# A change to a kernel

A Trainium2 kernel in Tile for eight cores. Each change is traced through the code before it is run; then its result is given, and at the end why.

## The inputs

From the reference program:

~~~python
kernel_name = 'mk_perceiver_d1_seqx_r4_ab7ae9'
~~~

The reference program's inputs, by name, type and shape, before any split over the cores:

~~~text
x: bfloat16 [1, 128, 256]
ctx_1024: bfloat16 [1, 12544, 256]
L0_xattn_W: bfloat16 [256, 256]
L0_xattn_b: bfloat16 [256]
L0_attn_proj_w: bfloat16 [256, 768]
L0_attn_proj_b: bfloat16 [768]
L0_attn_filter_time: bfloat16 [2, 1, 512, 256]
L0_ffn_norm_g: bfloat16 [256]
L0_ffn_norm_b: bfloat16 [256]
L0_ffn_slot_g: bfloat16 [256]
L0_ffn_slot_b: bfloat16 [256]
L0_ffn_scale: bfloat16 [1]
L0_ffn_slot_embeds: bfloat16 [16, 64, 256]
L0_ffn_Wg: bfloat16 [16, 256, 512]
L0_ffn_bg: bfloat16 [16, 512]
L0_ffn_Wu: bfloat16 [16, 256, 512]
L0_ffn_bu: bfloat16 [16, 512]
L0_ffn_Wd: bfloat16 [16, 512, 256]
L0_ffn_bd: bfloat16 [16, 256]
~~~

## The kernel

This version passes the check below.

~~~python
import numpy as np
import ml_dtypes
import concourse.bass as bass
from concourse import masks, mybir
BF = mybir.dt.bfloat16
F32 = mybir.dt.float32
AF = mybir.ActivationFunctionType
OP = mybir.AluOpType
AX = mybir.AxisListType
ALL = ("core_a", "core_b", "hbm")
EPS = 1e-5
KP = 112
GROUPS = ((4,), (3, 4), (3,))
def input_shard_spec():
    return {
        "ctx_1024": (None, ALL, None),
        "L0_attn_filter_time": (None, None, None, ALL),
        "L0_ffn_slot_embeds": (ALL, None, None),
        "L0_ffn_Wg": (ALL, None, None),
        "L0_ffn_bg": (ALL, None),
        "L0_ffn_Wu": (ALL, None, None),
        "L0_ffn_bu": (ALL, None),
        "L0_ffn_Wd": (ALL, None, None),
        "L0_ffn_bd": (ALL, None),
    }
def _constants():
    l = np.arange(128)
    th = np.pi * np.outer(l, 2 * l + 1) / 256.0
    fwd = np.concatenate([np.cos(th), -np.sin(th), np.sin(th)], 1)
    inv = np.concatenate([np.cos(th).T, -np.sin(th).T], 1) / 128.0
    sel = (l[:, None] % 16 == np.arange(16)[None, :]).astype(np.float64)
    pick8 = np.zeros((8, 512))
    for k in range(8):
        pick8[k, 64 * k : 64 * k + 64] = 1
    pick2 = np.zeros((8, 128))
    pick2[0, :64] = 1
    pick2[1, 64:] = 1
    a = np.concatenate([fwd, inv, sel], 1)
    b = np.concatenate([pick8, pick2], 1)
    return a.astype(ml_dtypes.bfloat16), b.astype(ml_dtypes.bfloat16)
def kernel(tc, ins, outs):
    nc = tc.nc
    out = outs[0]
    ctxd = ins["ctx_1024"]
    ca, cb = _constants()
    ctab = nc.inline_tensor(ca, name="ctab")
    btab = nc.inline_tensor(cb, name="btab")
    E = mybir.EngineType
    with (
        tc.sbuf_pool(name="sb", bufs=1) as sb,
        tc.psum_pool(name="pt", bufs=2) as pt,
        tc.psum_pool(name="pss", bufs=4) as pss,
        tc.psum_pool(name="po", bufs=2) as po,
    ):
        cnt = [0]
        def S(shape, dt=BF, nm="t"):
            cnt[0] += 1
            return sb.tile(shape, dt, name=f"{nm}{cnt[0]}")
        def PT():
            return pt.tile([128, 512], F32, name="ptb")
        def PS():
            return pss.tile([128, 512], F32, name="psb")
        def PO():
            return po.tile([128, 512], F32, name="pob")
        mm = nc.tensor.matmul
        V = nc.vector
        A = nc.scalar
        gmx = S([128, 8], F32, "gmx")
        orecv = S([128, 257], BF, "orecv")
        x1 = S([128, 256], BF, "x1")
        hyr = S([128, 8, 32], BF, "hyr")
        cst9 = S([128, 9, 2], F32, "cst")
        cst = cst9[:, 0:8, :]
        etr = S([128, 8, 128], BF, "etr")
        eor = [S([128, 8, 128], BF, "eor") for _ in range(2)]
        with (
            tc.collective(
                replica_groups=[list(range(8))],
                shared_outs=[gmx[:], orecv[:], x1[:], hyr[:], cst, etr[:], eor[0][:], eor[1][:]],
                sems=8,
            ) as cc,
            tc.manual_schedule(engines={E.PE, E.DVE, E.Activation, E.SP}),
        ):
            sems = list(cc.sems)
            def send(k, dst, src, **pat):
                inc = cc.remote_dma_broadcast_einops(dst, src, remote_sem=sems[k], **pat)
                cc.wait_inc(sems[k], inc, acquire=[dst])
            x = S([128, 256], BF, "x")
            nc.sync.dma_start(out=x[:], in_=ins["x"][0])
            W = S([128, 2, 256], BF, "W")
            A.dma_start(out=W[:], in_=ins["L0_xattn_W"][:].rearrange("(h p) d -> p h d", p=128))
            xb = S([128, 2], BF, "xb")
            with nc.allow_non_contiguous_dma(reason="per-channel vectors, one element per partition"):
                A.dma_start(out=xb[:], in_=ins["L0_xattn_b"][:].rearrange("(h p) -> p h", p=128))
            A.preload_act_table_set("natural_log_exp_and_others")
            ident32 = S([128, 128], F32, "id32")
            masks.make_identity(nc, ident32[:])
            zt = S([128, 512], BF, "zt")
            V.memset(zt[:], 0.0)
            ctx = []
            csrc = ctxd[0].rearrange("(p j) d -> p j d", p=KP)
            j0 = 0
            se = S([128, 256], BF, "se")
            for ci, n in enumerate(sum(GROUPS, ())):
                t = S([KP, n, 258], BF, "ctx")
                nc.sync.dma_start(out=t[:, :, 0:256], in_=csrc[:, j0 : j0 + n, :])
                nc.gpsimd.memset(t[:, :, 256:258], 1.0)
                ctx.append((t, n))
                j0 += n
                if ci == 1:
                    nc.sync.dma_start(out=se[:], in_=ins["L0_ffn_slot_embeds"][:].rearrange("e s d -> (e s) d"))
            pid = nc.gpsimd.partition_id()
            wp = S([128, 2, 3, 32], BF, "wp")
            for h in range(2):
                nc.gpsimd.dma_start(
                    out=wp[:, h, :, :],
                    in_=ins["L0_attn_proj_w"].rearrange("(h p) (t c) -> h p t c", p=128, t=3)[h, :, :, bass.ds(pid * 32, 32)],
                )
            pb = S([1, 3, 32], BF, "pb")
            nc.gpsimd.dma_start(
                out=pb[:], in_=ins["L0_attn_proj_b"][:].unsqueeze(0).rearrange("a (t c) -> a t c", t=3)[:, :, bass.ds(pid * 32, 32)]
            )
            xr = S([16, 256], BF, "xr")
            nc.gpsimd.dma_start(out=xr[:], in_=ins["x"][0][bass.ds(pid * 16, 16), :])
            C = S([128, 656], BF, "C")
            nc.sync.dma_start(out=C[:], in_=ctab[:, :])
            fwd = C[:, 0:256]
            sin = C[:, 256:384]
            inv = C[:, 384:640]
            sel = C[:, 640:656]
            filt = S([128, 2, 32], BF, "filt")
            nc.sync.dma_start(out=filt[:], in_=ins["L0_attn_filter_time"][:, 0, 0:128, :].rearrange("s l c -> l s c"))
            Wg = S([128, 2, 2, 512], BF, "Wg")
            Wu = S([128, 2, 2, 512], BF, "Wu")
            Wd = S([128, 2, 4, 256], BF, "Wd")
            for e in range(2):
                nc.sync.dma_start(out=Wg[:, e], in_=ins["L0_ffn_Wg"][e].rearrange("(h p) f -> p h f", p=128))
            for e in range(2):
                nc.sync.dma_start(out=Wu[:, e], in_=ins["L0_ffn_Wu"][e].rearrange("(h p) f -> p h f", p=128))
            vcols = S([128, 8], BF, "vcols")
            scol = S([128, 1], BF, "scol")
            with nc.allow_non_contiguous_dma(reason="per-channel vectors, one element per partition"):
                for i, nm in enumerate(("L0_ffn_norm_g", "L0_ffn_norm_b", "L0_ffn_slot_g", "L0_ffn_slot_b")):
                    nc.sync.dma_start(out=vcols[:, 2 * i : 2 * i + 2], in_=ins[nm][:].rearrange("(h p) -> p h", p=128))
                nc.sync.dma_start(out=scol[:], in_=ins["L0_ffn_scale"][:].unsqueeze(0).partition_broadcast(128))
            B = S([8, 640], BF, "B")
            pick8 = B[:, 0:512]
            pick2 = B[:, 512:640]
            nc.sync.dma_start(out=B[:], in_=btab[:, :])
            bgt = S([8, 128], BF, "bg")
            nc.sync.dma_start(out=bgt[:], in_=ins["L0_ffn_bg"][:].rearrange("e (c f) -> (e c) f", f=128))
            but = S([8, 128], BF, "bu")
            nc.sync.dma_start(out=but[:], in_=ins["L0_ffn_bu"][:].rearrange("e (c f) -> (e c) f", f=128))
            bdt = S([2, 256], BF, "bd")
            nc.sync.dma_start(out=bdt[:], in_=ins["L0_ffn_bd"][:, :])
            def ln_stats(src, n, eps, mulv):
                st = S([n, 6], F32, "st")
                V.bn_stats(out=st[:], in_=src)
                mv = S([n, 2], F32, "mv")
                V.bn_aggr(out=mv[:], in_=st[:])
                lg = S([n, 1], F32, "lg")
                A.activation(out=lg[:], in_=mv[:, 1:2], func=AF.Ln, bias=eps[0:n, :], scale=mulv)
                rs = S([n, 1], F32, "rs")
                A.activation(out=rs[:], in_=lg[:], func=AF.Exp, scale=-0.5)
                return mv, rs
            def normalize(dst, src, mv, rs):
                V.tensor_scalar(out=dst, in0=src, scalar1=mv[:, 0:1], scalar2=rs[:, 0:1], op0=OP.subtract, op1=OP.mult)
            def transposed(src):
                p = PT()
                pb_ = p[:].bitcast(BF)
                for h in range(2):
                    nc.tensor.transpose(out=pb_[:, h * 128 : h * 128 + 128], in_=src[:, h * 128 : h * 128 + 128], identity=ident[:])
                return pb_
            def spin(cols, alloc=PT):
                p = alloc()
                for c in cols:
                    mm(p[:, 0:c], lhsT=zt[:, 0:128], rhs=zt[:, 0:c], start=True, stop=True)
            ident = S([128, 128], BF, "ident")
            eps1 = S([128, 1], F32, "eps1")
            V.memset(eps1[:], EPS)
            eps2 = S([128, 1], F32, "eps2")
            V.memset(eps2[:], EPS * EPS)
            on1 = S([128, 128], BF, "on1")
            V.memset(on1[:], 1.0)
            o256 = S([128, 128], BF, "o256")
            V.memset(o256[:], 1.0 / 256)
            spin([512] * 5 + [256], PO)
            mv, rs = ln_stats(x[:], 128, eps1, 1.0)
            V.tensor_copy(out=ident[:], in_=ident32[:])
            Msb = S([128, 2, 2, 128], BF, "M")
            mps = [PS(), PS()]
            for h1 in range(2):
                for h in range(2):
                    mm(mps[h1][:, 0:256], lhsT=W[:, h, h1 * 128 : h1 * 128 + 128], rhs=W[:, h, :], start=h == 0, stop=h == 1)
            A.copy(out=Msb[:, 0], in_=mps[0][:, 0:256].rearrange("d (p e) -> d e p", e=2))
            xn = S([128, 256], BF, "xn")
            normalize(xn[:], x[:], mv, rs)
            A.copy(out=Msb[:, 1], in_=mps[1][:, 0:256].rearrange("d (p e) -> d e p", e=2))
            bwp = PO()
            bw = S([128, 2], F32, "bw")
            def ctx_t(i, copy):
                t, n = ctx[i]
                tp = PT()
                for j in range(n):
                    nc.tensor.transpose(out=tp[:, j * KP : (j + 1) * KP], in_=t[:, j, 0:256].bitcast(F32), identity=ident32[0:KP, 0:KP])
                cT = S([128, n * KP], F32, "cT")
                copy(out=cT[:], in_=tp[:, 0 : n * KP])
                return cT[:].bitcast(BF).rearrange("p (k e) -> p e k", e=2)
            xtp = transposed(xn)
            xnT = S([128, 2, 128], BF, "xnT")
            V.tensor_copy(out=xnT[:], in_=xtp[:, 0:256])
            sst = S([128, 6], F32, "sst")
            V.bn_stats(out=sst[:], in_=se[:])
            smv = S([128, 2], F32, "smv")
            V.bn_aggr(out=smv[:], in_=sst[:])
            c0 = ctx_t(0, A.copy)
            for e in range(2):
                for h in range(2):
                    mm(bwp[:, e : e + 1], lhsT=W[:, h, :].rearrange("k (p e) -> k e p", e=2)[:, e, :], rhs=xb[:, h : h + 1], start=h == 0, stop=h == 1)
            V.tensor_copy(out=bw[:], in_=bwp[:, 0:2])
            qps = PO()
            for e in range(2):
                for h in range(2):
                    mm(qps[:, e * 128 : e * 128 + 128], lhsT=Msb[:, h, e, :], rhs=xnT[:, h, :], start=h == 0, stop=h == 1)
            qT = S([128, 2, 128], BF, "qT")
            V.tensor_scalar(out=qT[:, 0], in0=qps[:, 0:128], scalar1=bw[:, 0:1], scalar2=None, op0=OP.add)
            V.tensor_scalar(out=qT[:, 1], in0=qps[:, 128:256], scalar1=bw[:, 1:2], scalar2=None, op0=OP.add)
            c1 = ctx_t(1, A.copy)
            nm = S([128, 3], F32, "nm")
            mx = S([128, 4], F32, "mx")
            GRP = [0, 1, 1, 2]
            def score(i, cTb):
                n = ctx[i][1]
                sp = PS()
                for e in range(2):
                    mm(sp[:, 0 : n * KP], lhsT=qT[:, e, :], rhs=cTb[:, e, :], start=e == 0, stop=e == 1)
                return sp
            def rowmax(i, sp):
                V.reduce_max(out=mx[:, i : i + 1], in_=sp[:, 0 : ctx[i][1] * KP], axis=AX.X)
            def probs(i, sp):
                n = ctx[i][1]
                P = S([128, n * KP], BF, "P")
                A.activation(out=P[:], in_=sp[:, 0 : n * KP], func=AF.Exp, bias=nm[:, GRP[i] : GRP[i] + 1], scale=1.0)
                return P
            def p_t(i, P, copy):
                n = ctx[i][1]
                pp = PT()
                ppb = pp[:].bitcast(BF)
                for j in range(n):
                    nc.tensor.transpose(out=ppb[0:KP, j * 128 : j * 128 + 128], in_=P[:, j * KP : (j + 1) * KP], identity=ident[:])
                PTs = S([KP, n * 128], BF, "PT")
                copy(out=PTs[:], in_=ppb[0:KP, 0 : n * 128])
                return PTs
            def pv(i, PTs, o):
                t, n = ctx[i]
                for j in range(n):
                    mm(o[:, 0:257], lhsT=PTs[:, j * 128 : j * 128 + 128], rhs=t[:, j, 0:257], start=i != 2 and j == 0, stop=i != 1 and j == n - 1)
            c2 = ctx_t(2, A.copy)
            s0 = score(0, c0)
            V.tensor_reduce(out=nm[:, 0:1], in_=s0[:, 0 : 4 * KP], axis=AX.X, op=OP.max, negate=True)
            c3 = ctx_t(3, A.copy)
            s1 = score(1, c1)
            rowmax(1, s1)
            P0 = probs(0, s0)
            s2 = score(2, c2)
            rowmax(2, s2)
            V.tensor_reduce(out=nm[:, 1:2], in_=mx[:, 1:3], axis=AX.X, op=OP.max, negate=True)
            s3 = score(3, c3)
            V.tensor_reduce(out=nm[:, 2:3], in_=s3[:, 0 : 3 * KP], axis=AX.X, op=OP.max, negate=True)
            P1 = probs(1, s1)
            P2 = probs(2, s2)
            P3 = probs(3, s3)
            T0 = p_t(0, P0, V.tensor_copy)
            nml = S([128, 1], F32, "nml")
            V.tensor_reduce(out=nml[:], in_=nm[:], axis=AX.X, op=OP.min)
            send(0, gmx[:], nml[:], repeat="R p c -> S p (R c)")
            OA = PO()
            OB = PO()
            OC = PS()
            T1 = p_t(1, P1, V.tensor_copy)
            pv(0, T0, OA)
            T2 = p_t(2, P2, V.tensor_copy)
            pv(1, T1, OB)
            ng = S([128, 1], F32, "ng")
            V.tensor_reduce(out=ng[:], in_=gmx[:], axis=AX.X, op=OP.min)
            T3 = p_t(3, P3, V.tensor_copy)
            pv(2, T2, OB)
            pv(3, T3, OC)
            eg = S([128, 3], F32, "eg")
            A.activation(out=eg[:], in_=nm[:], func=AF.Exp, bias=ng[:], scale=-1.0)
            otmp = S([128, 257], F32, "otmp")
            A.activation(out=otmp[:], in_=OA[:, 0:257], func=AF.Copy, scale=eg[:, 0:1])
            otm2 = S([128, 257], F32, "otm2")
            V.scalar_tensor_tensor(out=otm2[:], in0=OB[:, 0:257], scalar=eg[:, 1:2], in1=otmp[:], op0=OP.mult, op1=OP.add)
            osend = S([128, 257], BF, "osend")
            V.scalar_tensor_tensor(out=osend[:], in0=OC[:, 0:257], scalar=eg[:, 2:3], in1=otm2[:], op0=OP.mult, op1=OP.add)
            send(1, orecv[:], osend[:], rearrange="R (S p) f -> S (R p) f")
            cols = S([128, 8], F32, "cols")
            V.tensor_copy(out=cols[:], in_=vcols[:])
            sc32 = S([128, 1], F32, "sc32")
            V.tensor_copy(out=sc32[:], in_=scol[:])
            sgs = S([128, 4], F32, "sgs")
            V.tensor_scalar(out=sgs[:], in0=cols[:, 4:8], scalar1=sc32[:], scalar2=None, op0=OP.mult)
            fps = PO()
            for k, lh in enumerate((fwd[:, 0:128], sin, fwd[:, 128:256], fwd[:, 0:128])):
                mm(fps[:, k * 64 : k * 64 + 64], lhsT=lh, rhs=filt[:].rearrange("p s c -> p (s c)"), start=True, stop=True)
            wmp = PO()
            for h in range(2):
                mm(wmp[:, 0:96], lhsT=o256[:], rhs=wp[:, h].rearrange("p t c -> p (t c)"), start=h == 0, stop=h == 1)
            F4 = S([128, 4, 2, 32], F32, "F4")
            A.copy(out=F4[:], in_=fps[:, 0:256])
            w2 = S([128, 2, 96], BF, "w2")
            V.tensor_tensor(out=w2[:], in0=wp[:].rearrange("p h t c -> p h (t c)"), in1=wmp[:, 0:96].unsqueeze(1).to_broadcast([128, 2, 96]), op=OP.subtract)
            slg = S([128, 1], F32, "slg")
            A.activation(out=slg[:], in_=smv[:, 1:2], func=AF.Ln, bias=eps1[:], scale=1.0)
            srs = S([128, 1], F32, "srs")
            A.activation(out=srs[:], in_=slg[:], func=AF.Exp, scale=-0.5)
            sn = S([128, 256], BF, "sn")
            normalize(sn[:], se[:], smv, srs)
            pbp = PO()
            mm(pbp[:, 0:96], lhsT=on1[0:1, :], rhs=pb[:].rearrange("a t c -> a (t c)"), start=True, stop=True)
            pbB = S([128, 96], F32, "pbB")
            A.copy(out=pbB[:], in_=pbp[:, 0:96])
            gps = [PS(), PS()]
            ups = [PS(), PS()]
            def seed(dst, bt):
                for e in range(2):
                    mm(dst[e][:, 0:256], lhsT=bt[:], rhs=pick8[:, e * 256 : e * 256 + 256], start=True, stop=False, skip_group_check=True)
            def seed_b(dst, w):
                for e in range(2):
                    for c in range(4):
                        for h in range(2):
                            mm(
                                dst[e][:, c * 64 : c * 64 + 64],
                                lhsT=w[:, e, h, c * 128 : c * 128 + 128],
                                rhs=vcols[:, 2 + h : 3 + h].to_broadcast([128, 64]),
                                start=False,
                                stop=False,
                                skip_group_check=True,
                            )
            seed(gps, bgt)
            spin([512, 512, 256])
            rps = PT()
            mm(rps[0:16, 0:257], lhsT=sel, rhs=orecv[:], start=True, stop=True)
            stp = transposed(sn)
            seed(ups, but)
            seed_b(gps, Wg)
            spin([512, 512])
            rz = S([16, 1], F32, "rz")
            V.reciprocal(out=rz[:], in_=rps[0:16, 256:257])
            x1s = S([16, 256], BF, "x1s")
            V.scalar_tensor_tensor(out=x1s[:], in0=rps[0:16, 0:256], scalar=rz[:], in1=xr[:], op0=OP.mult, op1=OP.add)
            send(2, x1[:], x1s[:], repeat="R p f -> S (R p) f")
            seP = S([128, 2, 128], BF, "seP")
            seG = S([128, 2, 128], BF, "seG")
            for h in range(2):
                V.tensor_scalar(
                    out=seP[:, h], in0=stp[:, h * 128 : h * 128 + 128], scalar1=sgs[:, h : h + 1], scalar2=sgs[:, 2 + h : 3 + h], op0=OP.mult, op1=OP.add
                )
                A.activation(out=seG[:, h], in_=seP[:, h], func=AF.Copy, scale=cols[:, h : h + 1])
            xp = transposed(x1)
            x1T = S([128, 2, 128], BF, "x1T")
            A.copy(out=x1T[:], in_=xp[:, 0:256])
            spin([512, 384])
            V.memset(Wd[:, :, 0, 0:1], 0.0)
            for e in range(2):
                nc.sync.dma_start(out=Wd[:, e], in_=ins["L0_ffn_Wd"][e].rearrange("(c p) o -> p c o", p=128))
            mv, rs = ln_stats(x1[:], 128, eps1, 1.0)
            pps = PO()
            for h in range(2):
                mm(pps[:, 0:96], lhsT=x1T[:, h, :], rhs=w2[:, h], start=h == 0, stop=h == 1)
            spin([512, 512])
            v = S([128, 32], BF, "v0")
            V.scalar_tensor_tensor(out=v[:], in0=pps[:, 0:32], scalar=rs[:], in1=pbB[:, 0:32], op0=OP.mult, op1=OP.add)
            pg = S([128, 64], F32, "pg")
            V.scalar_tensor_tensor(out=pg[:], in0=pps[:, 32:96], scalar=rs[:], in1=pbB[:, 32:96], op0=OP.mult, op1=OP.add)
            for s in range(2):
                vp = PT()
                for q in range(2):
                    mm(vp[:, q * 32 : q * 32 + 32], lhsT=fwd[:, q * 128 : q * 128 + 128], rhs=v[:], start=True, stop=True)
                spin([384])
                pr = S([128, 2, 2, 32], BF, "pr")
                V.tensor_tensor(
                    out=pr[:],
                    in0=vp[:, 0:64].rearrange("p (b c) -> p b c", b=2).unsqueeze(1).to_broadcast([128, 2, 2, 32]),
                    in1=F4[:, :, s, :].rearrange("p (a b) c -> p a b c", a=2),
                    op=OP.mult,
                )
                yp = PO()
                for q in range(4):
                    mm(yp[:, 0:32], lhsT=inv[:, (q // 2) * 128 : (q // 2) * 128 + 128], rhs=pr[:, q // 2, q % 2, :], start=q == 0, stop=q == 3)
                if s == 0:
                    spin([384])
                v = S([128, 32], BF, "v")
                V.tensor_tensor(out=v[:], in0=yp[:, 0:32], in1=pg[:, s * 32 : s * 32 + 32], op=OP.mult)
            send(3, hyr[:], v[:], repeat="R p f -> S p R f")
            smp = PO()
            for h in range(2):
                mm(smp[:, 0:128], lhsT=o256[:], rhs=seG[:, h], start=h == 0, stop=h == 1)
            seC = S([128, 2, 128], BF, "seC")
            V.tensor_tensor(out=seC[:], in0=seG[:], in1=smp[:, 0:128].unsqueeze(1).to_broadcast([128, 2, 128]), op=OP.subtract)
            bsp = PT()
            for h in range(2):
                mm(bsp[:, 0:128], lhsT=vcols[:, 2 + h : 3 + h].to_broadcast([128, 128]), rhs=seP[:, h], start=h == 0, stop=h == 1)
            bse = S([128, 128], F32, "bse")
            A.copy(out=bse[:], in_=bsp[:, 0:128])
            seed_b(ups, Wu)
            spin([512])
            x2 = S([128, 256], BF, "x2")
            V.tensor_tensor(out=x2[:], in0=x1[:], in1=hyr[:].rearrange("p r c -> p (r c)"), op=OP.add)
            xp = transposed(x2)
            x2T = S([128, 2, 128], BF, "x2T")
            A.copy(out=x2T[:], in_=xp[:, 0:256])
            spin([512, 256])
            mv, rs = ln_stats(x2[:], 128, eps2, 1.0 + EPS)
            lps = PO()
            for h in range(2):
                mm(lps[:, 0:128], lhsT=x2T[:, h], rhs=seC[:, h], start=h == 0, stop=h == 1)
            spin([512, 512])
            L = S([128, 128], F32, "L")
            V.scalar_tensor_tensor(out=L[:], in0=lps[:, 0:128], scalar=rs[:], in1=bse[:], op0=OP.mult, op1=OP.add)
            lsn = PO()
            nc.tensor.transpose(out=lsn[:, 0:128], in_=L[:], identity=ident32[:])
            spin([512, 512, 384])
            gn = S([128, 256], BF, "gn")
            normalize(gn[:], x2[:], mv, rs)
            ndm = S([128, 1], F32, "ndm")
            V.tensor_reduce(out=ndm[:], in_=lsn[:, 0:128], axis=AX.X, op=OP.max, negate=True)
            D = S([128, 128], BF, "D")
            dz = S([128, 1], F32, "dz")
            A.activation(out=D[:], in_=lsn[:, 0:128], func=AF.Exp, bias=ndm[:], scale=1.0, accum_out=dz[:])
            cs = cst9[:, 8, :]
            V.tensor_reduce(out=cs[:, 0:1], in_=L[:], axis=AX.X, op=OP.max, negate=True)
            Ew = S([128, 128], BF, "Ew")
            A.activation(out=Ew[:], in_=L[:], func=AF.Exp, bias=cs[:, 0:1], scale=1.0, accum_out=cs[:, 1:2])
            send(4, cst, cs, repeat="R p f -> S p R f")
            gw = S([128, 1], F32, "gw")
            A.activation(out=gw[:], in_=cs[:, 1:2], func=AF.Gelu)
            dtp = PT()
            dtb = dtp[:].bitcast(BF)
            nc.tensor.transpose(out=dtb[:, 0:128], in_=D[:], identity=ident[:])
            spin([512], PO)
            rdz = S([128, 1], F32, "rdz")
            V.reciprocal(out=rdz[:], in_=dz[:])
            dg = S([128, 128], BF, "dg")
            V.tensor_scalar(out=dg[:], in0=ident[:], scalar1=rdz[:], scalar2=None, op0=OP.mult)
            dT = S([128, 128], BF, "dT")
            V.tensor_copy(out=dT[:], in_=dtb[:, 0:128])
            slp = PT()
            zp = PO()
            mm(zp[:, 0:128], lhsT=on1[:], rhs=dg[:], start=True, stop=True)
            for h in range(2):
                mm(slp[:, h * 128 : h * 128 + 128], lhsT=gn[:, h * 128 : h * 128 + 128], rhs=dT[:], start=True, stop=True)
            rz2 = S([128, 128], F32, "rz2")
            V.tensor_copy(out=rz2[:], in_=zp[:, 0:128])
            spin([512, 512], PO)
            sT = S([128, 2, 128], BF, "sT")
            for h in range(2):
                V.scalar_tensor_tensor(out=sT[:, h], in0=slp[:, h * 128 : h * 128 + 128], scalar=cols[:, h : h + 1], in1=rz2[:], op0=OP.mult, op1=OP.mult)
            def proj(dst, w, e, h):
                for c in range(4):
                    mm(
                        dst[e][:, c * 64 : c * 64 + 64],
                        lhsT=w[:, e, h, c * 128 : c * 128 + 128],
                        rhs=sT[:, h, e * 64 : e * 64 + 64],
                        start=False,
                        stop=h == 1,
                        skip_group_check=True,
                    )
            proj(gps, Wg, 0, 0)
            proj(gps, Wg, 1, 0)
            proj(gps, Wg, 0, 1)
            proj(ups, Wu, 0, 0)
            proj(ups, Wu, 0, 1)
            proj(gps, Wg, 1, 1)
            proj(ups, Wu, 1, 0)
            proj(ups, Wu, 1, 1)
            spin([512, 512])
            ngc = S([128, 1], F32, "ngc")
            V.tensor_reduce(out=ngc[:], in_=cst9[:, :, 0], axis=AX.X, op=OP.min)
            dlt = S([128, 9], F32, "dlt")
            V.tensor_scalar(out=dlt[:], in0=cst9[:, :, 0], scalar1=ngc[:], scalar2=None, op0=OP.subtract)
            th = S([128, 9], F32, "th")
            A.activation(out=th[:], in_=dlt[:], func=AF.Tanh, scale=0.5)
            th1 = S([128, 9], F32, "th1")
            V.tensor_scalar(out=th1[:], in0=th[:], scalar1=0.5, scalar2=0.5, op0=OP.mult, op1=OP.add)
            ga = S([128, 512], BF, "ga")
            hh = S([128, 512], BF, "hh")
            for e in range(2):
                A.activation(out=ga[:, e * 256 : e * 256 + 256], in_=gps[e][:, 0:256], func=AF.Gelu)
            V.tensor_tensor(out=hh[:, 0:256], in0=ups[0][:, 0:256], in1=ga[:, 0:256], op=OP.mult)
            rth = S([128, 9], F32, "rth")
            V.reciprocal(out=rth[:], in_=th1[:])
            V.tensor_tensor(out=hh[:, 256:512], in0=ups[1][:, 0:256], in1=ga[:, 256:512], op=OP.mult)
            wz = S([128, 9], F32, "wz")
            V.scalar_tensor_tensor(out=wz[:], in0=rth[:], scalar=-1.0, in1=cst9[:, :, 1], op0=OP.add, op1=OP.mult)
            zz = S([128, 1], F32, "zz")
            V.reduce_sum(out=zz[:], in_=wz[:, 0:8], axis=AX.X)
            ex = S([128, 1], F32, "ex")
            V.tensor_scalar(out=ex[:], in0=rth[:, 8:9], scalar1=-1.0, scalar2=None, op0=OP.add)
            rzz = S([128, 1], F32, "rzz")
            V.reciprocal(out=rzz[:], in_=zz[:])
            cg = S([128, 128], BF, "cg")
            V.tensor_scalar(out=cg[:], in0=ident[:], scalar1=ex[:], scalar2=rzz[:], op0=OP.mult, op1=OP.mult)
            etp = PT()
            mm(etp[:, 0:128], lhsT=Ew[:], rhs=cg[:], start=True, stop=True)
            eT = S([128, 128], BF, "eT")
            A.copy(out=eT[:], in_=etp[:, 0:128])
            send(5, etr[:], eT[:], repeat="R p f -> S p R f")
            dps = [PO(), PO()]
            for q in range(2):
                mm(dps[q][:, 0:128], lhsT=pick2[0:2, :], rhs=bdt[:, q * 128 : q * 128 + 128], start=True, stop=False, skip_group_check=True)
            for e, q in ((0, 0), (1, 0), (0, 1), (1, 1)):
                for c in range(4):
                    k = e * 4 + c
                    mm(
                        dps[q][e * 64 : e * 64 + 64, 0:128],
                        lhsT=hh[:, k * 64 : k * 64 + 64],
                        rhs=Wd[:, e, c, q * 128 : q * 128 + 128],
                        start=False,
                        stop=c == 3,
                        skip_group_check=True,
                    )
                if e == 1:
                    eo = S([128, 128], BF, "eo")
                    V.tensor_copy(out=eo[:], in_=dps[q][:, 0:128])
                    send(6 + q, eor[q][:], eo[:], repeat="R p f -> S p R f")
            fin = S([128, 256], BF, "fin")
            for q in range(2):
                fp = PT()
                for k in range(8):
                    mm(fp[:, 0:128], lhsT=etr[:, k, :], rhs=eor[q][:, k, :], start=k == 0, stop=k == 7)
                osl = slice(q * 128, q * 128 + 128)
                V.tensor_tensor(out=fin[:, osl], in0=fp[:, 0:128], in1=x2[:, osl], op=OP.add)
            nc.sync.dma_start(out=out[0], in_=fin[:])
~~~

## The check

Each version is built for the chip and then run in the instruction-level simulator with its race detector on. The run must end, and the outputs must be finite and agree with the reference within bounds. A version can fail by a data race, a semaphore race, a deadlock, NaN or inf, wrong values, a read of memory that it has not written, or a refusal by the build. The simulator fills memory that was never written with NaN and refuses most reads of bytes that still belong to an earlier tile. Tile gives a tile its slot at its first write; tiles of one tag take their slots in the order in which the code first writes them, while other ready work may be reordered; a deadlock over slots is found when the kernel is built.

## Change 1, to the kernel above

~~~diff
--- before.py
+++ after.py
@@ -1,7 +1,8 @@
 import numpy as np
 import ml_dtypes
 import concourse.bass as bass
-from concourse import masks, mybir
+from concourse import libnrt, masks, mybir
+from concourse.replica_groups import get_dma_mask_from_physical, logical_to_physical_core_id
 BF = mybir.dt.bfloat16
 F32 = mybir.dt.float32
 AF = mybir.ActivationFunctionType
@@ -506,8 +507,8 @@
             mm(etp[:, 0:128], lhsT=Ew[:], rhs=cg[:], start=True, stop=True)
             eT = S([128, 128], BF, "eT")
             A.copy(out=eT[:], in_=etp[:, 0:128])
-            send(5, etr[:], eT[:], repeat="R p f -> S p R f")
             dps = [PO(), PO()]
+            eos = [S([128, 128], BF, "eo") for _ in range(2)]
             for q in range(2):
                 mm(dps[q][:, 0:128], lhsT=pick2[0:2, :], rhs=bdt[:, q * 128 : q * 128 + 128], start=True, stop=False, skip_group_check=True)
             for e, q in ((0, 0), (1, 0), (0, 1), (1, 1)):
@@ -522,9 +523,28 @@
                         skip_group_check=True,
                     )
                 if e == 1:
-                    eo = S([128, 128], BF, "eo")
+                    eo = eos[q]
                     V.tensor_copy(out=eo[:], in_=dps[q][:, 0:128])
-                    send(6 + q, eor[q][:], eo[:], repeat="R p f -> S p R f")
+            parts = ((etr, eT, 5), (eor[0], eos[0], 6), (eor[1], eos[1], 7))
+            for arm in tc.SwitchCoreId([E.Pool], n=512):
+                me = int(arm) % 128
+                rank = arm.logical % 8
+                base = arm.logical - rank
+                peers = [logical_to_physical_core_id(base + r, arm.node_id_4) for r in range(8)]
+                to = libnrt.PhysicalAddress.from_phys(peers[0], node_id=arm.node_id_4)
+                for dst, src, k in parts:
+                    cc.remote_dma(
+                        dst[:, rank, :],
+                        src[:],
+                        remote_sem=sems[k],
+                        pid=to.pnc,
+                        routing_id=to.rid,
+                        dma_engine_mask=get_dma_mask_from_physical(me, peers[0]),
+                    )
+                if rank == 0:
+                    for dst, src, k in parts:
+                        inc = sum(bin(get_dma_mask_from_physical(p, peers[0])).count("1") for p in peers)
+                        cc.wait_inc(sems[k], inc, acquire=[dst[:]])
             fin = S([128, 256], BF, "fin")
             for q in range(2):
                 fp = PT()
~~~

### Trace

1. Hunks in the diff's order.
- Imports: adds `libnrt`, `get_dma_mask_from_physical` and `logical_to_physical_core_id`. No memory is touched.
- After `A.copy(out=eT[:], ...)`: removes `send(5, etr[:], eT[:], ...)`, that is, a broadcast to eight cores with semaphore 5 and the wait that acquires `etr`.
- Before the bias matmuls: `eos = [S([128, 128], BF, "eo") ...]`, two bf16 tiles of 256 bytes per partition.
- In the down-projection loop: `eo = eos[q]`, and `send(6 + q, eor[q][:], eo[:], ...)` is removed with its wait.
- After the loop: `tc.SwitchCoreId([E.Pool], n=512)`. Each arm issues three `cc.remote_dma` to `peers[0]` with semaphores 5, 6 and 7. Three `cc.wait_inc` calls exist only under `if rank == 0`.

2. Space and slots. The earlier code called `S([128, 128], BF, "eo")` once for q=0 and once for q=1, with a numbered name each time. The new list makes the same two tiles under distinct names. A slot is taken at the first write, which is still `V.tensor_copy(out=eo[:], in_=dps[q][:, 0:128])`. SBUF growth is zero. The PSUM tags keep their order: `dps` takes two "pob" tiles, and the final `fp` tiles come from "ptb" after `etp`. The two `dps` banks are each read once by VectorE, and no new "pob" tile is requested before those reads. This place closes.

3. Sources of the new transfers. `parts = ((etr, eT, 5), (eor[0], eos[0], 6), (eor[1], eos[1], 7))`. `eT` is written in full, [128,128], by `A.copy`. `eos[0]` is written at (e,q)=(1,0) and `eos[1]` at (1,1). The transfers are traced after all three writes, so each read has a writer under that name, and Tile supplies the cross-engine semaphores. None of the three sources is rewritten later, so a slow outgoing read meets no overwrite.

4. Addresses at the destination. For rank r the destination is `dst[:, rank, :]`, shape [128,128], out of [128,8,128]. Rank 0 fills block 0, rank 3 block 3, rank 7 block 7. The eight writes into the target core are disjoint and together cover all 1024 columns. The old pattern `"R p f -> S p R f"` put sender R in the same block, so the layout matches the matmuls that read `etr[:, k, :]` and `eor[q][:, k, :]`.

5. Which core is the target? `base = arm.logical - rank` and `peers = [...]` for r in 0..7, but `to = libnrt.PhysicalAddress.from_phys(peers[0], ...)` is fixed. There is no loop over `peers` around `cc.remote_dma`. For arm rank 0 the target is rank 0 itself; for rank 3 it is rank 0; for rank 7 it is rank 0. Each core therefore issues three transfers instead of three broadcasts, and only rank 0 receives. Ranks 1 to 7 receive nothing in `etr`, `eor[0]` or `eor[1]`.

6. Semaphore counts on rank 0. `inc` sums the set bits of the eight senders' masks, the same masks that each sender passes as `dma_engine_mask`. The Trainium skill states that each participating engine's last descriptor posts a +1 after that engine's data, and that only the full count means that all data landed. The sum over all eight senders is consistent with that, provided the helper counts one per engine in the mask; its body is left out. Semaphores 5, 6 and 7 each serve one buffer, so no other transfer can fill a count. A wait met early is not shown by these lines, and neither is a hang.

7. Does rank 0's PE wait for the data? `cc.wait_inc(sems[k], inc, acquire=[dst[:]])` names `etr`, `eor[0]` and `eor[1]` in the rank 0 arm, ahead of the `fin` loop. The acquire ties the later matmul reads to that wait. On rank 0 the reads are covered.

8. Ranks 1 to 7: does a wait or another writer cover the reads? The removed sends each carried `cc.wait_inc(sems[k], inc, acquire=[dst])` on every core. The replacement is skipped when `rank != 0`. Absence of a wait also means absence of a hang, so these cores go straight on.

9. Search for another writer of `etr` and `eor`. They are allocated as `etr = S([128, 8, 128], BF, "etr")` and `eor = [S(...) for _ in range(2)]`. No memset touches them; the memsets are on `zt`, the ctx columns, `eps1`, `eps2`, `on1`, `o256` and `Wd`. The names are numbered in a pool with `bufs=1`, so no earlier tile's bytes lie under them. On ranks 1 to 7 the local block is not written either: the core's own part goes to rank 0 only. All 1024 columns of each of the three tiles are unwritten there.

10. Are those bytes read on ranks 1 to 7? The `fin` loop stands outside the switch. For q=0, k=0, `mm(fp[:, 0:128], lhsT=etr[:, 0, :], rhs=eor[0][:, 0, :], start=True, ...)` reads two unwritten blocks; k=3 reads blocks 3; k=7 reads blocks 7 with stop. For q=1 it is the same with `eor[1]`. Nothing in the loop depends on rank. The fill is NaN, so every product is NaN and `fp[:, 0:128]` is NaN in all columns.

11. Where the NaN goes. `V.tensor_tensor(out=fin[:, osl], in0=fp[:, 0:128], in1=x2[:, osl], op=OP.add)` keeps it, for q=0 columns 0..127 and for q=1 columns 128..255. `nc.sync.dma_start(out=out[0], in_=fin[:])` also stands outside the switch, so seven cores write an output that is entirely NaN. Rank 0 writes a correct `fin`. Whether only rank 0's output is compared is not in the printed lines; even then the NaN arises on the way on the other seven.

12. Remaining places. The transfers are issued from Pool and move SBUF to SBUF in one dtype, with no PSUM operand, so GpSimd's lack of PSUM access is not engaged. The switch builds 512 arms; whether that form is accepted inside the collective rests on unseen builder code. Two cores writing one destination block was considered in step 4 and does not occur.

13. Weighing. The gather itself is coherent for rank 0. The fault certain on every schedule is that ranks 1 to 7 multiply `etr` and `eor` blocks that no instruction wrote. The likely first sign is NaN from the final matmuls into `fin` and `out`; a direct report of an unwritten read is the near alternative. A pass would need the check to look at rank 0 alone and to ignore NaN elsewhere. The forecast is a failure by NaN.

Verdict before the run: it produces NaN or inf (chance of passing: 17 in 100).

### Result

The version read memory that it had not written, or went out of bounds.

~~~text
concourse.bass_interp.WorkerFailure: Worker process crashed during simulation: 2 (exit code 1), 3 (exit code 1), 4 (exit code 1), 5 (exit code 1), 6 (exit code 1), 7 (exit code 1), 8 (exit code 1)
Worker 2 raised RuntimeError: Attempt to read data for sbuf tensor etr6_111 (id: 11) accessed memory that's uninitialized
(The other workers' errors are in this exception's `raised`, and on stderr.)
~~~

## Why change 1 failed

Another version passed the same check. Against the failing version:

~~~diff
--- before.py
+++ after.py
@@ -74,6 +74,8 @@
         cst = cst9[:, 0:8, :]
         etr = S([128, 8, 128], BF, "etr")
         eor = [S([128, 8, 128], BF, "eor") for _ in range(2)]
+        for t in (etr, *eor):
+            nc.gpsimd.memset(t[:].rearrange("p r f -> p (r f)").bitcast(F32), 0.0)
         with (
             tc.collective(
                 replica_groups=[list(range(8))],
~~~

The message names `etr6`, the sixth tile from `S`: gmx, orecv, x1, hyr, cst, etr. In every arm the target is `to = libnrt.PhysicalAddress.from_phys(peers[0], ...)`, so `cc.remote_dma(dst[:, rank, :], ...)` writes `etr` and both `eor` only on rank 0. On ranks 1 to 7 nothing writes them. The only reads of `etr` are `lhsT=etr[:, k, :]` in the `fin` loop outside the switch, so such a read is the one refused. Seven of eight workers, 2 to 8, fail, which fits ranks 1 to 7.

The rank 0 `cc.wait_inc` does not protect the others: a read after the join waits for the largest announced count, but the join pads the other arms up to it, with no data behind the padding. In the kernel before change 1, sends 5 to 7 with `repeat="R p f -> S p R f"` filled all eight blocks on every core.

The deciding rule, refusal of unwritten bytes, comes from the message. The `nc.gpsimd.memset(..., 0.0)` loop before the collective gives the bytes a writer. It silences the read: ranks 1 to 7 still receive nothing and write `x2` plus zero. That this passes suggests only rank 0's output counts, which is not printed. On a chip, without the memset, rank 0's result would be unaffected and the others would write stale-data results; whether that harms is unclear. Not run.

The trace in hindsight. The forecast named NaN; the run was a refused read, which step 13 listed only as "the near alternative". The cause was right, reached in steps 5, 9 and 10.

Step 8 is false: "Absence of a wait". The reads after the join do wait for the largest count; the join pads ranks 1 to 7 up to it, so they still proceed without data.

The end of step 10 is false: "every product is NaN". The read is refused before any product is formed. Step 11 is false: "seven cores write an output that is entirely NaN". The seven workers stopped at the `etr` read. Step 13, "failure by NaN", falls with it.

Steps 6 and 12 left the mask helper and the switch form open: the switch was built, while the result does not settle the mask count. Step 11's doubt about which outputs are compared is made likely, not proved, by the passing version.

To carry over. When a broadcast becomes a gather to one core, check that every core that still runs the consuming code has its own writer for the received buffers; a wait announced in one Switch arm supplies no data to the others.
